# A change to a kernel

A Trainium2 kernel in raw Bass. Each change is traced through the code before it is run; then its result is given, and at the end why.

## The inputs

The reference program's inputs, by name, type and shape:

~~~text
L0_attn_x: float32 [4, 1024, 128]
L0_attn_qkv_w: float32 [384, 128]
L0_attn_temperature: float32 [16, 1, 1]
L0_attn_proj_w: float32 [128, 128]
L0_attn_proj_b: float32 [128]
L0_ffn_weight_q: int8 [128, 128]
L0_ffn_weight_scale: float32 [128]
L0_ffn_bias: float32 [128]
L1_attn_Wq: float32 [128, 128]
L1_attn_Wk: float32 [128, 128]
L1_attn_Wv: float32 [128, 128]
L1_attn_q_gamma: float32 [8]
L1_attn_q_beta: float32 [8]
L1_attn_k_gamma: float32 [8]
L1_attn_k_beta: float32 [8]
L1_attn_Wo: float32 [128, 128]
L1_attn_bo: float32 [128]
L1_ffn_w_gate: int32 [384, 128]
L1_ffn_w_up: int32 [384, 128]
L1_ffn_w_down: int32 [128, 384]
~~~

## The kernel

This version passes the check below. Parts that the changes do not touch are left out, as marked.

~~~python
from contextlib import ExitStack
import numpy as np
import concourse.bass as bass
from concourse import mybir
ALU = mybir.AluOpType
ACT = mybir.ActivationFunctionType
AX = mybir.AxisListType
F32 = mybir.dt.float32
F32R = mybir.dt.float32r
BF16 = mybir.dt.bfloat16
I32 = mybir.dt.int32
I8 = mybir.dt.int8
P = 128
B, S, C = 4, 1024, 128
H, D = 16, 8
GH = 4
GB = H // GH
HR = P // GH
SR = HR // 2
HALF = 512
NH2 = S // HALF
KT = S // P
TC = HALF // P
NCH = B * S // HALF
HID = 384
NJ = HID // P
PARTS = 2
PRODUCTS = PARTS * PARTS
SLOTS = 3
PS = 8
KB = 4
VB = 4
BK = HALF // 32
ACC, SIDE = 6, 7
LN_EPS = 1e-5
MAGIC = float(3 << 22)
RSQRT_SEED = 0x5F1FFFF9
RSQRT_STEP = 0.703952253
BOUND = 60.0
MARGIN = 1.01
NR = GH * TC
CHUNKS = [(0, 0), (0, 1), (0, 2), (0, 3), (1, 0), (0, 4), (1, 1), (0, 5),
          (1, 2), (0, 6), (1, 3), (0, 7), (1, 4), (1, 5), (1, 6), (1, 7)]
PASSES = [(layer, c // NH2, c % NH2, g) for layer, c in CHUNKS for g in range(GB)]
NP = len(PASSES)
def keys_of(layer, qh):
    return HALF * (qh + 1) if layer else S
# ... lines 48 to 69 left out
STEPS = []
# ... lines 71 to 73 left out
NS = len(STEPS)
HOLDS = [[s for s in range(NS) if p_ in [x[0] for x in STEPS[s][1]]] for p_ in range(NP)]
FIRST, LAST_STEP = [x[0] for x in HOLDS], [x[-1] for x in HOLDS]
STEPS = [(*x, FIRST[x[0]] == s, LAST_STEP[x[0]] == s) for s, x in enumerate(STEPS)]
MASKED = [2 * sum(x[3] for x in STEPS[:s + 1]) for s in range(NS)]
def passes_of(layer, c):
    return [p for p, (l, b, qh, g) in enumerate(PASSES) if (l, b * NH2 + qh) == (layer, c)]
def first_slot(p):
    return (2 * FIRST[p] - 3) // 2 if p else 0
LN_UNITS = [("dve", n, 0) for n in ("ln_stats", "ln_aggr", "ln_rs1", "ln_rs2", "ln_out")]
QKT = [("pe", "qkT", 1), ("pe", "qkT", 0)]
PREP = [("pe", "qkv", t) for t in range(TC)] + \
       [("dve", n, 0) for n in ("square", "norms", "rs1", "rs2", "scale")] + QKT
MID = LN_UNITS + \
# ... lines 88 to 92 left out
LAST = LN_UNITS + [("pe", "normT", 0)] + \
# ... lines 94 to 96 left out
CONSTS = [("dve", "weights", 0), ("dve", "centre", 0), ("dve", "rot", 0), ("dve", "rot", 1)]
UNITS = {"prep": PREP, "mid": MID, "last": LAST, "consts": CONSTS}
def lane(name, c):
    return "mid" if (name, c) == ("last", NCH - 2) else name
def norm_number(name, c):
    return c + 1 if name == "mid" or c < NCH - 2 else NCH + 1 if c == NCH - 2 else NCH - 1
TANH_AT = 2
FIRST_KEYS = [("prep", 1, "pe", "firstT", 1), ("prep", 1, "dve", "scale_k", 0), ("prep", 1, "pe", "qkT", 1), ("prep", 1, "dve", "scale_q", 0), ("prep", 1, "pe", "qkT", 0)]
def lanes():
    unit = lambda name, c: [(name, c, *u) for u in UNITS[name]]
    turns = []
    for p in range(1, NP, 2):
        turns.append((None, p, "dve", "turn", p))
        if PASSES[p][3] == GB - 1 and p < NP - 1:
            turns += [(None, p, "dve", "yT", p), (None, p, "pe", "proj", p)]
    return {"p": FIRST_KEYS + [u for c in range(2, NCH) for u in unit("prep", c)],
            "m": [u for c in range(NCH) for u in unit("mid", c)] + unit("last", NCH - 2),
            "l": [u for c in range(NCH - 2) for u in unit("last", c)],
            "c": unit("consts", 0), "t": turns}
ORDER = """
# ... lines 117 to 138 left out
def side_order():
    left = {k: iter(x) for k, x in lanes().items()}
    slots = ORDER.split()
    assert len(slots) == NS + 1
    order = [[next(left[k]) for k in x if k in left] for x in slots]
    assert all(next(x, None) is None for x in left.values())
    return order, {s for s, x in enumerate(slots) if "<" in x}, {s for s, x in enumerate(slots) if "|" in x}
SIDE_ORDER, FRONT, BETWEEN = side_order()
def number_fills():
    out, n = {}, 0
    for name, c, e, what, k in [x for items in SIDE_ORDER for x in items]:
        if e == "pe":
            out[name, c, what, k] = n
            n += 1
    return out
FILL = number_fills()
def slot_of(name, c, what, k):
    for s, items in enumerate(SIDE_ORDER):
        for x in items:
            if (x[0], x[1], x[3], x[4]) == (name, c, what, k):
                return s
    assert (name, c) in (("prep", 0), ("prep", 1), ("last", NCH - 1)), (name, c, what, k)
    return -1 if name == "prep" else NS + 1
def check_order():
    for p, (layer, b, qh, g) in enumerate(PASSES):
        job = ("prep", "mid")[layer]
        if p >= GB:
            for c in range(b * NH2, b * NH2 + (NH2 if layer == 0 else qh + 1)):
                assert slot_of(job, c, "qkT", 0) < first_slot(p) - 1, (p, c)
        for c in range((b + 2) * NH2, min((b + 3) * NH2, NCH)):
            assert slot_of(job, c, "qkv", TC - 1) > LAST_STEP[p - VB] + 4 if p >= VB else True, (p, c)
    outs = [slot_of("last", c, "ln_out_y", 1) for c in range(NCH)]
    assert outs == sorted(outs), outs
check_order()
class Chain:
    def __init__(self, eng, sem):
        self.eng, self.sem, self.n = eng, sem, 0
    def step(self, ins):
        self.n += 1
        ins.then_inc(self.sem, 1)
        return self.n
    def need(self):
        self.eng.wait_ge(self.sem, self.n)
    def link(self, ins):
        self.step(ins)
        self.need()
def bc(ap, shape):
    return ap.to_broadcast(shape)
def rsqrt_first(v, ch, y, x, t):
    ch.link(v.tensor_scalar(y.bitcast(I32), x.bitcast(I32), -0.5, float(RSQRT_SEED), ALU.mult, ALU.add))
    ch.link(v.scalar_tensor_tensor(out=t, in0=y, scalar=-RSQRT_STEP, in1=y, op0=ALU.mult, op1=ALU.mult))
    ch.link(v.tensor_tensor(t, t, x, ALU.mult))
    ch.link(v.scalar_tensor_tensor(out=y, in0=t, scalar=RSQRT_STEP * 2.38924456, in1=y, op0=ALU.add, op1=ALU.mult))
def rsqrt_second(v, ch, y, x, t):
    root = 0.375 ** 0.5
    ch.link(v.scalar_tensor_tensor(out=t, in0=y, scalar=root, in1=y, op0=ALU.mult, op1=ALU.mult))
    ch.link(v.tensor_tensor(t, t, x, ALU.mult))
    ch.link(v.scalar_tensor_tensor(out=t, in0=t, scalar=-1.25 / root, in1=t, op0=ALU.add, op1=ALU.mult))
    ch.link(v.scalar_tensor_tensor(out=y, in0=t, scalar=1.875, in1=y, op0=ALU.add, op1=ALU.mult))
def program(nc, a, ctx):
    sb = lambda n, s, d: ctx.enter_context(nc.sbuf_tensor(n, s, d))
    sem = lambda n: ctx.enter_context(nc.semaphore(n))
    parts_dram = nc.dram_tensor("parts_scratch", (2, 2, B, GB * P, S), F32, kind="Internal").ap()
    shift_dram = nc.dram_tensor("shift_scratch", (GH * PARTS, HALF), F32, kind="Internal").ap()
# ... lines 203 to 222 left out
    k_st = sb("k_st", [P, KB, S], F32R)
# ... lines 224 to 239 left out
    warm = sb("warm", [P, HALF], BF16)
    job = {}
    for name in ("prep", "mid"):
        job[name] = {
            "qkv": sb(f"{name}_qkv", [P, TC, 3 * C], F32),
            "qk": sb(f"{name}_qk", [P, TC, 2 * C], F32), "st": sb(f"{name}_st", [P, 3, TC * 32], F32),
            "part": sb(f"{name}_part", [P, 2, PARTS, HALF], F32R),
        }
# ... lines 248 to 269 left out
    gate_sb = sb("gate_sb", [P, 2, HALF], F32)
    ps = ctx.enter_context(nc.psum_tensor("ps", [P, 8, HALF], F32))
    acc, side = ps[:, ACC, :], ps[:, SIDE, :]
    FIRST_BANK, V_BANK = (5, 4), 5
    side_b = side.bitcast(BF16)[:, 0:HALF]
    def slot(k):
        q = k % SLOTS
        return ps[:, 2 * q:2 * q + 2, :]
    w_in, small_in, late_in = sem("w_in"), sem("small_in"), sem("late_in")
    x_first_in, x_rest_in = sem("x_first_in"), sem("x_rest_in")
    pool_consts, flags_made, late_consts = sem("pool_consts"), sem("flags_made"), sem("late_consts")
    rows_in = [sem(f"rows_in{n}") for n in range(KB)]
    second_rows_in = sem("second_rows_in")
    v_in, more_v_in = sem("v_in"), sem("more_v_in")
    scores_ready = sem("scores_ready")
    probs_ready = sem("probs_ready")
    masked = sem("masked")
    sums_ready = sem("sums_ready")
    sums_turned = sem("sums_turned")
    side_filled, side_read = sem("side_filled"), sem("side_read")
    x_in = [sem(f"x_in{n}") for n in range(2)]
    warm_ready, head_qkv, norms_ready = sem("warm_ready"), sem("head_qkv"), sem("norms_ready")
    tcol_made, first_scaled, first_turned = sem("tcol_made"), sem("first_scaled"), sem("first_turned")
    first_signed, first_made, head_high = sem("first_signed"), sem("first_made"), sem("head_high")
# ... lines 294 to 298 left out
    qkv_copied = sem("qkv_copied")
    v_stored = named("v_stored")
    qk_ready = named("qk_ready")
    parts_ready = sem("parts_ready")
    parts_out = {n: [sem(f"{n}_{x}_out") for x in ("q", "k")] for n in job}
    second_k_out = sem("second_k_out")
    own = {n: sem(f"{n}_own") for n in ("prep", "mid", "last", "turn")}
    xq_ready = sem("xq_ready")
    bias_added = sem("bias_added")
    attn_ready, norm_ready = sem("attn_ready"), {n: sem(f"{n}_norm") for n in tok}
    tanh_ready, out_ready, y_out = sem("tanh_ready"), sem("out_ready"), sem("y_out")
    row_scores, row_read, shift_made = sem("row_scores"), sem("row_read"), sem("shift_made")
    shiftT_ps, shift_copied, shift_own = sem("shiftT_ps"), sem("shift_copied"), sem("shift_own")
    shift_out, shift_in = sem("shift_out"), sem("shift_in")
    POOL_CONSTS = 11
    HEAD_SQUARES = 2
    WARM = 8
    NLATE = 9
    layer_job = ("prep", "mid")
    buffers = lambda name, c: job["mid" if (name, c) == ("prep", 1) else name]
    PAIR = 2 * P
    pair = lambda h: slice(h * PAIR, (h + 1) * PAIR)
    tiles = lambda h: slice(2 * h, 2 * h + 2)
    TURN_BANK, DOWN_BANK = (4, 5), (ACC, SIDE, 0, 1)
    HOLD = (5, 18, 2, 2, 6)
    th_of = lambda j: th[:, 0, :] if j == 0 else th_end[j - 1]
    tiles_of = lambda c: slice((c % NH2) * TC, (c % NH2 + 1) * TC)
    def chunks_needed(layer, b, qh):
        return b * NH2 + (NH2 if layer == 0 else qh + 1)
    def first_rows(eng, p, u, dst, y):
        part = job["prep"]["part"][p * HR:(p + 1) * HR, u, y % PARTS if u else y // PARTS, :]
        eng.dma_start(dst[y:P:PRODUCTS, p, 0:HALF].bitcast(F32), part.bitcast(F32)).then_inc(rows_in[p], 16)
    def parts_sent(eng, name, u, n):
        pools = (name, u) == ("prep", 1) and n > 1
        eng.wait_ge(parts_out[name][u], 16 * PARTS * (n - pools))
        if pools:
            eng.wait_ge(second_k_out, 16 * PARTS)
    def wait_copied(eng, name, c):
        if (name, c) in (("prep", 0), ("prep", 1)):
            eng.wait_ge(qkv_copied, c + 1)
        else:
            eng.wait_ge(side_read, FILL[name, c, "qkv", TC - 1] + 1)
    def send_parts(eng, name, c, u):
        if (name, c) == ("prep", 0):
            eng.wait_ge(parts_ready, 2 - u)
        else:
            eng.wait_ge(side_read, FILL[name, c, "qkT", u] + 1)
        view = parts_dram[layer_job.index(name), u, c // NH2].rearrange("(r y) s -> r y s", y=PRODUCTS)
        for p in range(PARTS):
            y = slice(p, PRODUCTS, PARTS) if u else slice(p * PARTS, (p + 1) * PARTS)
            eng.dma_start(view[:, y, (c % NH2) * HALF:(c % NH2 + 1) * HALF],
                         bc(buffers(name, c)["part"][:, u, p, :].bitcast(F32).unsqueeze(1), [P, PARTS, HALF])
                         ).then_inc(second_k_out if (name, c, u) == ("prep", 1, 1) else parts_out[name][u], 16)
    block = ctx.enter_context(nc.Block())
    @block.sync
    def _(sp):
        def load_x(c):
            if c >= 2:
                wait_copied(sp, "prep", c - 2)
            sp.dma_start(xT[:, c % 2, :], a["xT"][:, c * HALF:(c + 1) * HALF]).then_inc(x_in[c % 2], 16)
        def rows(p, u, dst, cols, done):
            layer, b, qh, g = PASSES[p]
            sp.dma_start(dst.bitcast(F32), parts_dram[layer, u, b, g * P:(g + 1) * P, cols]).then_inc(done, 16)
        def load_rows(p):
            layer, b, qh, g = PASSES[p]
            for u in range(2):
                parts_sent(sp, layer_job[layer], u, chunks_needed(layer, b, qh))
            if p >= KB:
                sp.wait_ge(scores_ready, 2 * (LAST_STEP[p - KB] + 1))
            keys = keys_of(layer, qh)
            rows(p, 1, k_st[:, p % KB, 0:keys], slice(0, keys), rows_in[p % KB])
            rows(p, 0, q_st[:, p % KB, :], slice(qh * HALF, (qh + 1) * HALF), rows_in[p % KB])
        def store_parts(name, c, u):
            send_parts(sp, name, c, u)
        def store_out(c):
            if c == NCH - 1:
                for h in range(2):
                    sp.wait_ge(*((out_act, 1) if h else (out_ready, c + 1)))
                    sp.dma_start(a["out"][c * HALF + h * PAIR:c * HALF + (h + 1) * PAIR, :].rearrange("(t p) c -> p t c", p=P),
                                 yo[:, tiles(h), :]).then_inc(y_out, 16)
                return
            sp.wait_ge(out_ready, c + 1)
            sp.dma_start(a["out"][c * HALF:(c + 1) * HALF, :].rearrange("(t p) c -> p t c", p=P), yo[:]).then_inc(y_out, 16)
# ... lines 382 to 384 left out
        for dst, src in ((w_qkv[1], a["w1_qkv"]),
                         (w_out[:, 0, :], a["w0_proj"]), (w_out[:, 1, :], a["w1_out"]),
                         (w_ffn8[:], a["w0_ffn"]), (w_hid_i[:, 0, :], a["w_gate"]),
                         (w_hid_i[:, 1, :], a["w_up"]),
                         (w_hid_i[:, 2, :].rearrange("p (j c) -> p j c", j=NJ),
                          a["w_down"].rearrange("(j p) c -> p j c", p=P)),
                         (vecs[:].rearrange("p n c -> p (n c)"), a["vecs"].partition_broadcast(P)),
                         (rope[:].rearrange("p t a d -> p t (a d)"), a["rope"].rearrange("(t p) a -> p t a", p=P))):
            sp.dma_start(dst, src).then_inc(late_in, 16)
        load_x(2)
        for u, dst in ((1, k_st), (0, q_st)):
            for low in range(PARTS):
                sp.wait_ge(*((parts_ready, 2 - u) if low else (head_high, 2 - u)))
                for y in range(PRODUCTS):
                    if (y % PARTS if u else y // PARTS) == low:
                        first_rows(sp, 1, u, dst, y)
        sp.wait_ge(flags_made, 1)
        far_scores = sp.value_load(far_any[0:1, 0:1], min_val=0, max_val=1)
        sp.wait_ge(side_read, FILL["prep", 1, "qkT", 1] + 1)
        for y in range(PRODUCTS):
            sp.dma_start(k_st[y:P:PRODUCTS, 1, HALF:S].bitcast(F32),
                         job["mid"]["part"][HR:2 * HR, 1, y % PARTS, :].bitcast(F32)).then_inc(second_rows_in, 16)
        store_parts("prep", 0, 1)
        store_parts("prep", 0, 0)
        store_parts("prep", 1, 0)
        def shift_rows(p):
            sp.wait_ge(shift_copied, p + 1)
            sp.dma_start(shift_dram.rearrange("r (t q) -> (r t) q", q=P), shiftT[:]).then_inc(shift_out, 16)
            sp.wait_ge(shift_out, p * 16 + 16)
            for h in range(GH):
                sp.dma_start(shift_st[h * HR:h * HR + PARTS, p % 2, :].bitcast(F32),
                             shift_dram[h * PARTS:(h + 1) * PARTS, :]).then_inc(shift_in, 16)
        todo = [(first_slot(p), 0, "shifts", p, None) for p in range(NP)]
        for p in range(2, NP):
# ... lines 419 to 431 left out
        def steps(shifted):
            for _, _, what, n, u in todo:
# ... lines 434 to 438 left out
                elif what == "x_all":
                    sp.dma_start(x_all[:, n, :, :], a["x"][n * HALF:(n + 1) * HALF, :]
                                 .rearrange("(t p) c -> p t c", p=P)).then_inc(x_rest_in if n else x_first_in, 16)
                elif what == "x":
                    load_x(n)
# ... lines 444 to 456 left out
    def _(pool):
        g_ = nc.gpsimd
        g_.memset(ident[:], 0.0).then_inc(pool_consts, 1)
        pool.wait_ge(pool_consts, 1)
        g_.affine_select(out=ident[:], in_=ident[:], compare_op=ALU.not_equal, fill=1.0, base=0,
                         pattern=[[-1, P]], channel_multiplier=1).then_inc(pool_consts, 1)
        g_.memset(v_st[:, 0], 0.0).then_inc(pool_consts, 1)
        pool.wait_ge(pool_consts, 3)
        g_.memset(v_st[:, 0, :, :, D:D + 1], 1.0).then_inc(pool_consts, 1)
        def store_v(name, c):
            wait_copied(pool, name, c)
            g_.tensor_copy(v_all[:, layer_job.index(name), c // NH2 % 2, tiles_of(c), :],
                           buffers(name, c)["qkv"][:, :, 2 * C:3 * C]).then_inc(v_stored[name], 1)
        def copy_v(p, t):
            layer, b, qh, g = PASSES[p]
            return g_.tensor_copy(v_st[:, p % VB, t, :, p % 2 * SR:p % 2 * SR + D], v_all[:, layer, b % 2, t, g * GH * D:(g + 1) * GH * D]
                                  .rearrange("p t (h d) -> p t h d", d=D))
        def load_v(p):
            layer, b, qh, g = PASSES[p]
            if p >= VB:
                pool.wait_ge(sums_ready, LAST_STEP[p - VB] + 1)
            pool.wait_ge(v_stored[layer_job[layer]], chunks_needed(layer, b, qh))
            copy_v(p, slice(0, keys_of(layer, qh) // P)).then_inc(v_in, 1)
        def add_bias(p):
            layer, b, qh, g = PASSES[p]
            c = b * NH2 + qh
            if p == GB - 1:
                pool.wait_ge(late_in, 16 * NLATE)
                pool.wait_ge(x_first_in, 16)
            elif p == 2 * GB - 1:
                pool.wait_ge(x_rest_in, 16 * (NCH - 1))
            if layer:
                pool.wait_ge(side_filled, FILL["mid", c, "normT", 0] + 1)
            g_.tensor_tensor(x_all[:, c, :, :], x_all[:, c, :, :], bc(vecs[:, 3 * layer, :].unsqueeze(1), [P, TC, C]),
                             ALU.add).then_inc(bias_added, 1)
        def mask(s):
            for pr in range(2):
                k = 2 * s + pr
                pool.wait_ge(probs_ready, k + 1)
                for x, kt, lo, at, n in STEPS[s][1]:
                    block_ = probs[:, k % PS, :, at:at + P]
                    op = g_.affine_select(out=block_, in_=block_, compare_op=ALU.is_ge, fill=0.0, base=0,
                                          pattern=[[0, 2], [1, P]], channel_multiplier=-1)
                op.then_inc(masked, 1)
        pool.wait_ge(qkv_copied, 1)
        pool.sem_inc(v_stored["prep"], 1)
        pool.wait_ge(pool_consts, 4)
        copy_v(0, slice(0, TC)).then_inc(v_in, 1)
        store_v("prep", 1)
        pool.wait_ge(v_stored["prep"], 2)
        copy_v(0, slice(TC, KT)).then_inc(more_v_in, 1)
        g_.memset(v_st[:, 1:VB], 0.0).then_inc(pool_consts, 1)
        g_.memset(future[:], 0.0).then_inc(pool_consts, 1)
        pool.wait_ge(pool_consts, 6)
        g_.memset(v_st[:, 1:VB:2, :, :, SR + D:SR + D + 1], 1.0).then_inc(pool_consts, 1)
        g_.memset(v_st[:, 2, :, :, D:D + 1], 1.0).then_inc(pool_consts, 1)
        g_.affine_select(out=future[:], in_=future[:], compare_op=ALU.is_ge, fill=-1e38, base=0,
                         pattern=[[-1, P]], channel_multiplier=1).then_inc(pool_consts, 1)
        g_.tensor_copy(ident_b[:], ident[:]).then_inc(pool_consts, 1)
        pool.wait_ge(pool_consts, 10)
        g_.memset(shift_parts[:].bitcast(F32), 0.0).then_inc(pool_consts, 1)
        g_.memset(ones_st[:].bitcast(F32), 1.0).then_inc(pool_consts, 1)
        todo = [(slot_of("prep", 1, "qkT", 1) + 1, 0, "send", 1)] + [(s + 1, 0, "mask", s) for s in range(NS) if STEPS[s][3]]
        for p in range(1, NP):
            layer, b, qh, g = PASSES[p]
            got = [slot_of(layer_job[layer], c, "qkv", TC - 1) for c in range(chunks_needed(layer, b, qh))]
            todo.append((max([LAST_STEP[p - VB] + 3 if p >= VB else 0] + [s + 1 for s in got]), 2, "load", p))
        for name in job:
            for c in range(2 if name == "prep" else 0, NCH):
                todo.append((slot_of(name, c, "qkv", TC - 1) + 1, 1, name, c))
        todo += [(FIRST[p - 1], 3, "bias", p) for p in range(GB - 1, NP, GB)]
        todo.sort(key=lambda x: x[:2])
# ... lines 529 to 540 left out
    def _(act):
        def tanh(c, j):
            act.wait_ge(side_read, FILL["last", c, "gate", j] + 1)
            nc.scalar.activation(th[:, j % 2, :], gate_sb[:, j % 2, :], ACT.Tanh, scale=0.5 / 127).then_inc(tanh_ready, 1)
        def head():
            act.dma_start(w_cols[:, 0:3 * C + 6], a["w0_qkv"]).then_inc(w_in, 16)
            act.dma_start(small[:], a["small"].partition_broadcast(P)).then_inc(small_in, 16)
            def square(n, src, sums_):
                if n:
                    act.wait_ge(norms_ready, n)
                nc.scalar.activation(squares, src, ACT.Square, accum_out=sums_).then_inc(norms_ready, 1)
            act.wait_ge(head_qkv, 1)
            for t in range(TC):
                square(t, ps[:, ACC, t * P:(t + 1) * P], job["prep"]["st"][:, 0, 2 * t:2 * t + 1])
            act.wait_ge(head_qkv, 3)
            nc.scalar.activation(v_all[:, 0, 0, tiles_of(0), :], ps[:, V_BANK, :].rearrange("p (t c) -> p t c", t=TC),
                                 ACT.Copy).then_inc(qkv_copied, 1)
            for t in range(TC):
                act.wait_ge(head_qkv, 4 + t)
                for u in range(2 if t < HEAD_SQUARES else 0):
                    square(TC + 2 * t + u, ps[:, t, u * C:(u + 1) * C], job["mid"]["st"][:, 0, 2 * t + u:2 * t + u + 1])
                if t == HEAD_SQUARES:
                    act.wait_ge(tcol_made, 1)
                    for u in (1, 0):
                        act.wait_ge(first_turned, 2 - u)
                        nc.scalar.activation(first_sign[:, u, :], ps[:, FIRST_BANK[u], :], ACT.Copy,
                                             scale=(sign_q, sign_k)[u]).then_inc(first_signed, 1)
                op = nc.scalar.activation(job["mid"]["qkv"][:, t, :], ps[:, t, 0:3 * C], ACT.Copy)
            op.then_inc(qkv_copied, 1)
        head()
        for s in range(NS):
            p, tiles_, w, m, first, last = STEPS[s]
            for pr in range(2):
                k = 2 * s + pr
                act.wait_ge(scores_ready, k + 1)
                nc.scalar.activation(probs[:, k % PS, :, 0:w], slot(k)[:, :, 0:w], ACT.Exp).then_inc(probs_ready, 1)
            for name, c, e, what, j in SIDE_ORDER[s - TANH_AT] if s >= TANH_AT else []:
                if what == "gate":
                    tanh(c, j)
        for s in range(NS, NS + TANH_AT + 1):
            for name, c, e, what, j in SIDE_ORDER[s - TANH_AT]:
                if what == "gate":
                    tanh(c, j)
        def scaled(t, dst, src):
            return nc.scalar.activation(dst, src, ACT.Identity,
                                        bias=tok["last"]["st"][:, 3, t:t + 1], scale=tok["last"]["st"][:, 2, t:t + 1])
# ... lines 587 to 589 left out
        for h in range(2):
            act.wait_ge(end_turned, h + 1)
            nc.scalar.activation(yTp[:, 0, pair(h)], ps[:, TURN_BANK[h], 0:PAIR], ACT.Copy).then_inc(end_high, 1)
        for j in range(NJ):
            act.wait_ge(end_filled, 2 * j + 1)
# ... lines 595 to 601 left out
    def _(pe):
        mm, tp = nc.tensor.matmul, nc.tensor.transpose
        def turn4(src, dst, idn):
            for t in range(TC):
                last_ = tp(dst[:, t * P:(t + 1) * P], src(t), idn[:])
            return last_
        def hold(n, bank):
            for _ in range(n):
                mm(ps[:, bank, :], warm[:, 0:P], warm[:], start=True, stop=True)
        def quarters(dst, src, w, first=True, last=True):
            for n in range(P // HR):
                row = slice(n * HR, (n + 1) * HR)
                last_ = mm(dst[row, :], src[:, row], w, start=first, stop=last)
            return last_
        def down(k):
            for j in range(NJ):
                last_ = quarters(side[:, k * P:(k + 1) * P], hT[:, j, k * P:(k + 1) * P], w_down[:, j * P:(j + 1) * P],
                                 j == 0, j == NJ - 1)
            return last_
        def end():
# ... lines 622 to 627 left out
            for h in range(2):
                pe.wait_ge(end_attn, h + 1)
                for t in range(2 * h, 2 * h + 2):
                    mm(ps[:, t, 0:P], attn[:, t * P:(t + 1) * P], w_out[:, 1, :], start=False, stop=True).then_inc(end_proj, 1)
            hold(HOLD[1], TURN_BANK[0])
            for t in range(TC):
# ... lines 634 to 644 left out
            for u in range(2):
                part(u, 0, 1).then_inc(end_filled, 1)
            for j in range(1, NJ):
                for u in range(2):
                    part(u, j, 0)
                    part(u, j, 1).then_inc(end_filled, 1)
            residual = lambda t: mm(ps[:, DOWN_BANK[t], 0:P], ident[:], tok["last"]["y1"][:, t, :], start=True, stop=False)
            for t in range(2):
# ... lines 653 to 664 left out
        def stage(name, c, what, k):
            fill = FILL[name, c, what, k]
            pe.wait_ge(*((side_read, fill) if fill else (parts_ready, 2)))
            if what == "proj":
                layer, b, qh, g = PASSES[k]
# ... lines 670 to 696 left out
                    last_ = mm(side, w_hid[:, 0 if what == "gate" else 1, k * P:(k + 1) * P], yTp[:, n, :],
                               start=(n == 0), stop=(n == PARTS - 1))
            elif what == "down":
                last_ = down(k)
            last_.then_inc(side_filled, 1)
        def scores(k, shifted):
            s, tiles_ = k // 2, STEPS[k // 2][1]
            for p in dict.fromkeys(x[0] for x in tiles_):
                if k % 2 == 0 and FIRST[p] == s:
                    pe.wait_ge(*((first_made, 2) if not p else (rows_in[p % KB], 32 * (p // KB + 1) + {0: -32, 1: 32 * PRODUCTS - 32}.get(p % KB, 0))))
                    if shifted:
                        shifts(p)
            if k % 2 == 0 and tiles_[0][0:2] == (0, TC):
                pe.wait_ge(side_read, FILL["prep", 1, "firstT", 1] + 1)
            if k % 2 == 0 and tiles_[0][0:2] == (1, TC):
                pe.wait_ge(second_rows_in, 16 * PRODUCTS)
            if k >= SLOTS:
                pe.wait_ge(probs_ready, k - SLOTS + 1)
            for p, kt, lo, at, n in tiles_:
                for e in range(2):
                    h = k % 2 * 2 + e
                    row = slice(h * HR, (h + 1) * HR)
                    last_ = mm(slot(k)[:, e, at:at + n], k_st[row, p % KB, kt * P:(kt + 1) * P],
                               q_st[row, p % KB, lo:HALF], start=True, stop=not shifted)
                    if shifted:
                        row = slice(h * HR, h * HR + PARTS)
                        last_ = mm(slot(k)[:, e, at:at + n], ones_st[row, :], shift_st[row, p % 2, lo:HALF], start=False, stop=True)
            last_.then_inc(scores_ready, 1)
        def sums(s):
            _, tiles_, w, m, _, _ = STEPS[s]
            for p in dict.fromkeys(x[0] for x in tiles_):
                if FIRST[p] == s:
                    pe.wait_ge(v_in, p + 1)
                    if p and p % 2 == 0:
                        pe.wait_ge(sums_turned, p // 2)
            if not s:
                pe.wait_ge(parts_ready, 2)
            if tiles_[0][0:2] == (0, TC):
                pe.wait_ge(more_v_in, 1)
            if m:
                pe.wait_ge(masked, MASKED[s])
            else:
                pe.wait_ge(probs_ready, 2 * s + 2)
            for x, (p, kt, lo, at, n) in enumerate(tiles_):
                for h in range(GH):
                    last_ = mm(acc[HR * h:HR * (h + 1), lo:HALF], v_st[:, p % VB, kt, h, :],
                               probs[:, (2 * s + h // 2) % PS, h % 2, at:at + n], start=FIRST[p] == s and p % 2 == 0 and x == 0,
                               stop=LAST_STEP[p] == s and p % 2 == 1 and x == len(tiles_) - 1, skip_group_check=True)
            last_.then_inc(sums_ready, 1)
        def shifts(p):
            layer, b, qh, g = PASSES[p]
            k = 2 * FIRST[p]
            if k:
                pe.wait_ge(probs_ready, k)
            if p == 0:
                pe.wait_ge(side_read, FILL["prep", 1, "firstT", 1] + 1)
            elif p == 1:
                pe.wait_ge(second_rows_in, 16 * PRODUCTS)
            if p == 0:
                pe.wait_ge(pool_consts, POOL_CONSTS + 1)
            for r in range(NR):
                h, t = divmod(r, TC)
                if p * NR + r >= 2:
                    pe.wait_ge(row_read, p * NR + r - 1)
                keys = qh * HALF + (t + 1) * P if layer else S
                row = slice(h * HR, (h + 1) * HR)
                for kh in range(-(-keys // HALF)):
                    w = min(HALF, keys - kh * HALF)
                    last_ = mm(ps[:, 2 * (r % 2) + kh, 0:w], q_st[row, p % KB, t * P:(t + 1) * P],
                               k_st[row, p % KB, kh * HALF:kh * HALF + w], start=True, stop=True)
                last_.then_inc(row_scores, 1)
            pe.wait_ge(shift_made, p + 1)
            tp(ps[:, 4, 0:P], shift_parts[:].bitcast(F32).rearrange("p z h a t -> p (z h a t)"), ident[:]).then_inc(shiftT_ps, 1)
            pe.wait_ge(shift_in, 64 * (p + 1))
        def keep_warm(n, bank):
            for _ in range(n):
                mm(ps[:, bank, :], warm[:, 0:P], warm[:], start=True, stop=True)
        pe.wait_ge(warm_ready, 1)
        keep_warm(WARM, 0)
        pe.wait_ge(w_in, 16)
        pe.wait_ge(x_in[0], 16)
        for n, bank in enumerate((ACC, SIDE, V_BANK)):
            for t in range(TC):
                last_ = mm(ps[:, bank, t * P:(t + 1) * P], xT[:, 0, t * P:(t + 1) * P], w_qkv[0][:, n * C:(n + 1) * C],
                           start=True, stop=True)
            last_.then_inc(head_qkv, 1)
        pe.wait_ge(x_in[1], 16)
        for t in range(TC):
            mm(ps[:, t, 0:3 * C], xT[:, 1, t * P:(t + 1) * P], w_qkv[0], start=True, stop=True).then_inc(head_qkv, 1)
        pe.wait_ge(pool_consts, 2)
        pe.wait_ge(qkv_copied, 1)
        for u in (1, 0):
            pe.wait_ge(first_scaled, 2 - u)
            for t in range(TC):
                last_ = tp(ps[:, FIRST_BANK[u], t * P:(t + 1) * P], first_qk[:, t, u, :, :].rearrange("p f y -> p (f y)"), ident[:])
            last_.then_inc(first_turned, 1)
        pe.wait_ge(flags_made, 1)
        far_scores = pe.value_load(far_any[0:1, 0:1], min_val=0, max_val=1)
        pe.wait_ge(qkv_copied, 2)
        def head_turn(u):
            pe.wait_ge(qk_ready["prep"], 2 - u)
            turn4(lambda t: job["prep"]["qk"][:, t, u * C:(u + 1) * C], ps[:, ACC + u, :], ident).then_inc(head_turned, 1)
        def steps(shifted):
            if shifted:
                head_turn(1)
                head_turn(0)
# ... lines 803 to 805 left out
            for k in range(SLOTS):
                scores(k, shifted)
            if not shifted:
                head_turn(1)
                head_turn(0)
            for s in range(NS + 1):
                for k in (2 * s + 3, 2 * s + 4):
                    if k < 2 * NS:
                        scores(k, shifted)
                    if k % 2 and s in BETWEEN:
                        sums(s - 1)
                if s and s not in FRONT and s not in BETWEEN:
                    sums(s - 1)
                for name, c, e, what, k in SIDE_ORDER[s]:
                    if e == "pe" and not (shifted and (name, c, e, what, k) in FIRST_KEYS):
                        stage(name, c, what, k)
                if s in FRONT:
                    sums(s - 1)
            end()
# ... lines 825 to 829 left out
    def _(dve):
# ... lines 831 to 835 left out
        def first_consts():
            v.memset(warm[:], 0.0).then_inc(warm_ready, 1)
            ch = cc
            dve.wait_ge(w_in, 16)
# ... lines 840 to 847 left out
            ch.link(ts(gb[:, :, 0, :], gb[:, :, 0, :], float(D) ** -0.5, None, ALU.mult))
        def flags(part):
            ch = cc
            m = cst[:, 0, :]
# ... lines 852 to 892 left out
        side_t = side.rearrange("p (t c) -> p t c", t=TC)
        def layernorm(name, what, src, dst, done=None):
            ch, s_, bn = chain[name], tok[name]["st"], tok[name]["bn"]
            if what == "ln_stats":
# ... lines 897 to 1052 left out
        def read(name, c, what, k):
# ... lines 1054 to 1078 left out
            elif what == "qkv":
                if k == 0 and c:
                    dve.wait_ge(v_stored[name], c)
                if k == 0 and (name, c) == ("mid", 0):
                    dve.wait_ge(v_stored["prep"], 2)
                v.tensor_copy(job[name]["qkv"][:, k, :], side[:, 0:3 * C]).then_inc(side_read, 1)
                if k == TC - 1:
                    got()
# ... lines 1087 to 1090 left out
            elif what == "qkT":
                part, ch = buffers(name, c)["part"], chain[name]
                if k == 1 and c and (name, c) != ("prep", 1):
                    for u in range(2):
                        parts_sent(dve, name, u, c)
                if k == 1 and (name, c) == ("mid", 0):
                    for u in range(2):
                        parts_sent(dve, "prep", u, 2)
                    dve.wait_ge(second_rows_in, 16 * PRODUCTS)
                if k == 1 and (name, c) == ("prep", 2):
                    dve.wait_ge(rows_in[1], 32 * PRODUCTS)
                if name == "prep" and k == 0:
                    ch.link(ts(part[:, 0, 0, :], side, tcol, None, ALU.mult))
                    stt(out=part[:, 0, 1, :], in0=side, scalar=tcol, in1=part[:, 0, 0, :].bitcast(F32), op0=ALU.mult,
                        op1=ALU.subtract).then_inc(side_read, 1)
                else:
                    ch.link(v.tensor_copy(part[:, k, 0, :], side))
                    tt(part[:, k, 1, :], side, part[:, k, 0, :].bitcast(F32), ALU.subtract).then_inc(side_read, 1)
            elif what == "gate":
                v.tensor_copy(gate_sb[:, k % 2, :], side).then_inc(side_read, 1)
# ... lines 1111 to 1120 left out
        def shifts(p):
            layer, b, qh, g = PASSES[p]
            ch = shift_chain
            if p == 0:
                dve.wait_ge(pool_consts, POOL_CONSTS + 1)
            for r in range(NR):
                h, t = divmod(r, TC)
                dve.wait_ge(row_scores, p * NR + (r + 1))
                keys = qh * HALF + (t + 1) * P if layer else S
                row = ps[:, 2 * (r % 2):2 * (r % 2) + 2, :].rearrange("p a s -> p (a s)")
                if layer:
                    ch.link(tt(row[:, keys - P:keys], row[:, keys - P:keys], future[:], ALU.add))
                v.tensor_reduce(row_max[:, h, t:t + 1], row[:, 0:keys], AX.X, ALU.max,
                                negate=True).then_inc(row_read, 1)
            dve.wait_ge(row_read, (p + 1) * NR)
            m = row_max[:]
            ch.link(v.tensor_copy(shift_parts[:, 0, :, 0, :], m))
            tt(shift_parts[:, 0, :, 1, :], m, shift_parts[:, 0, :, 0, :].bitcast(F32),
               ALU.subtract).then_inc(shift_made, 1)
            dve.wait_ge(shiftT_ps, p + 1)
            ch.link(v.tensor_copy(shiftT[:], ps[0:GH * PARTS * TC, 4, 0:P]))
            dve.sem_inc(shift_copied, 1)
        def units(items):
            for name, c, e, what, k in items:
                read(name, c, what, k) if e == "pe" else piece(name, c, what, k)
        def head():
            ch, part, qk = chain["prep"], job["prep"]["part"], job["prep"]["qk"]
            per = lambda c, k: buffers("prep", c)["st"][:, k, 0:2 * TC].rearrange("p (t u) -> p t u", u=2)
            by_t = lambda x: x.rearrange("p (t c) -> p t c", t=TC)
            roots = lambda c: [rows_norm("prep", c, what) for what in ("rs1", "rs2")]
            dve.wait_ge(head_qkv, 2)
            bn, mv, mean2 = tok["last"]["bn"], tok["last"]["st"][:, 0, :], tok["last"]["st"][:, 1, 0:TC]
            mean, var = mv[:, 0:2 * TC:2], mv[:, 1:2 * TC:2]
            for t in range(TC):
                ch.step(v.bn_stats(bn[:, t, :], by_t(side)[:, t, :]))
            ch.need()
            for t in range(TC):
                ch.step(v.bn_aggr(mv[:, 2 * t:2 * t + 2], bn[:, t, :]))
            ch.need()
            ch.link(stt(out=mean2, in0=mean, scalar=float(C), in1=mean, op0=ALU.mult, op1=ALU.mult))
            ch.link(stt(out=per(0, 0)[:, :, 1], in0=var, scalar=float(C), in1=mean2, op0=ALU.mult, op1=ALU.add))
            dve.wait_ge(norms_ready, TC)
            roots(0)
            for u in (1, 0):
                op = tt(first_qk[:, :, u, :, :], by_t(ps[:, ACC + u, :])[:, :, 0:HR].unsqueeze(3).to_broadcast([P, TC, HR, PRODUCTS]),
                        per(0, 1)[:, :, u].unsqueeze(2).unsqueeze(3).to_broadcast([P, TC, HR, PRODUCTS]), ALU.mult)
                op.then_inc(first_scaled, 1)
            flags(1)
            for u, dst in ((1, k_st[:, 0, 0:HALF]), (0, q_st[:, 0, :])):
                dve.wait_ge(first_signed, 2 - u)
                stt(out=dst, in0=ps[:, FIRST_BANK[u], :], scalar=(low_q, low_k)[u], in1=first_sign[:, u, :].bitcast(F32),
                    op0=ALU.mult, op1=ALU.add).then_inc(first_made, 1)
            for u in (1, 0):
                tt(qk[:, :, u * C:(u + 1) * C], by_t(ps[:, ACC + u, :]), bc(per(0, 1)[:, :, u].unsqueeze(2), [P, TC, C]),
                   ALU.mult).then_inc(qk_ready["prep"], 1)
            dve.wait_ge(head_turned, 1)
            v.tensor_copy(part[:, 1, 0, :], side).then_inc(head_high, 1)
            dve.wait_ge(head_high, 1)
            tt(part[:, 1, 1, :], side, part[:, 1, 0, :].bitcast(F32), ALU.subtract).then_inc(parts_ready, 1)
            dve.wait_ge(head_turned, 2)
            ts(part[:, 0, 0, :], acc, tcol, None, ALU.mult).then_inc(head_high, 1)
            dve.wait_ge(head_high, 2)
            stt(out=part[:, 0, 1, :], in0=acc, scalar=tcol, in1=part[:, 0, 0, :].bitcast(F32), op0=ALU.mult,
                op1=ALU.subtract).then_inc(parts_ready, 1)
            dve.wait_ge(qkv_copied, 2)
            late = slice(HEAD_SQUARES, TC)
            wide = lambda x: x.rearrange("p t (u c) -> p t u c", u=2)
            rest = job["mid"]["sq"][:, late, :]
            ch.link(tt(rest, job["mid"]["qkv"][:, late, 0:2 * C], job["mid"]["qkv"][:, late, 0:2 * C], ALU.mult))
            ch.link(v.tensor_reduce(per(1, 0)[:, late, :], wide(rest), AX.X, ALU.add))
            dve.wait_ge(norms_ready, TC + 2 * HEAD_SQUARES)
            roots(1)
            tt(first_qk[:, :, 1, :, :], job["mid"]["qkv"][:, :, C:C + HR].unsqueeze(3).to_broadcast([P, TC, HR, PRODUCTS]),
               per(1, 1)[:, :, 1].unsqueeze(2).unsqueeze(3).to_broadcast([P, TC, HR, PRODUCTS]), ALU.mult).then_inc(first_scaled, 1)
        first_consts()
        flags(0)
# ... lines 1197 to 1199 left out
        def steps(shifted):
            for s in range(NS + 1):
                if shifted:
                    for p in range(NP):
                        if first_slot(p) == s:
                            shifts(p)
                units([x for x in SIDE_ORDER[s] if x not in FIRST_KEYS])
            end()
# ... lines 1208 to 1216 left out
def rope_table():
    pos = np.arange(S, dtype=np.float32)[:, None]
    di = np.arange(0, D, 2, dtype=np.float32) / np.float32(D)
    theta = pos * np.exp(-di * np.float32(np.log(10000.0)), dtype=np.float32)
    cos = np.repeat(np.cos(theta), 2, axis=1)
    sin = np.repeat(np.sin(theta), 2, axis=1)
    sin[:, :D // 2] *= -1
    return np.ascontiguousarray(np.concatenate([cos, sin], axis=1), dtype=np.float32)
def low_and_sign():
    y = np.arange(P) % PRODUCTS
    low = np.stack([y // PARTS, y % PARTS]).astype(np.float32)
    return np.stack([low[0], 1 - 2 * low[0], low[1], 1 - 2 * low[1]], axis=1)
def rows_by_pass(w):
    return w.reshape(GB, GH, D, C).transpose(1, 0, 2, 3).reshape(P, C)
def kernel(**inputs):
# ... lines 1232 to 1251 left out
    a = {k: nc.dram_tensor("in_" + k, v.shape, mybir.dt.from_np(v.dtype), kind="ExternalInput").ap() for k, v in arrays.items()}
    a["out"] = nc.dram_tensor("out", (B * S, C), F32, kind="ExternalOutput").ap()
# ... lines 1254 to 1258 left out
~~~

## The check

Each version is built for the chip and then run in the instruction-level simulator with its race detector on. The run must end, and the outputs must be finite and agree with the reference within bounds. A version can fail by a data race, a semaphore race, a deadlock, NaN or inf, wrong values, a read of memory that it has not written, or a refusal by the build. The simulator fills memory that was never written with NaN and refuses most reads of bytes that still belong to an earlier tile.

## Change 1, to the kernel above

~~~diff
--- before.py
+++ after.py
@@ -312,7 +312,7 @@
     shift_out, shift_in = sem("shift_out"), sem("shift_in")
     POOL_CONSTS = 11
     HEAD_SQUARES = 2
-    WARM = 8
+    WARM = (8, 3, 26, (4, 5, 7))
     NLATE = 9
     layer_job = ("prep", "mid")
     buffers = lambda name, c: job["mid" if (name, c) == ("prep", 1) else name]
@@ -393,7 +393,7 @@
             sp.dma_start(dst, src).then_inc(late_in, 16)
         load_x(2)
         for u, dst in ((1, k_st), (0, q_st)):
-            for low in range(PARTS):
+            for low in range(PARTS - u):
                 sp.wait_ge(*((parts_ready, 2 - u) if low else (head_high, 2 - u)))
                 for y in range(PRODUCTS):
                     if (y % PARTS if u else y // PARTS) == low:
@@ -498,13 +498,6 @@
                     op = g_.affine_select(out=block_, in_=block_, compare_op=ALU.is_ge, fill=0.0, base=0,
                                           pattern=[[0, 2], [1, P]], channel_multiplier=-1)
                 op.then_inc(masked, 1)
-        pool.wait_ge(qkv_copied, 1)
-        pool.sem_inc(v_stored["prep"], 1)
-        pool.wait_ge(pool_consts, 4)
-        copy_v(0, slice(0, TC)).then_inc(v_in, 1)
-        store_v("prep", 1)
-        pool.wait_ge(v_stored["prep"], 2)
-        copy_v(0, slice(TC, KT)).then_inc(more_v_in, 1)
         g_.memset(v_st[:, 1:VB], 0.0).then_inc(pool_consts, 1)
         g_.memset(future[:], 0.0).then_inc(pool_consts, 1)
         pool.wait_ge(pool_consts, 6)
@@ -516,6 +509,16 @@
         pool.wait_ge(pool_consts, 10)
         g_.memset(shift_parts[:].bitcast(F32), 0.0).then_inc(pool_consts, 1)
         g_.memset(ones_st[:].bitcast(F32), 1.0).then_inc(pool_consts, 1)
+        pool.wait_ge(qkv_copied, 1)
+        pool.sem_inc(v_stored["prep"], 1)
+        pool.wait_ge(pool_consts, POOL_CONSTS + 1)
+        copy_v(0, slice(0, TC)).then_inc(v_in, 1)
+        store_v("prep", 1)
+        pool.wait_ge(v_stored["prep"], 2)
+        copy_v(0, slice(TC, KT)).then_inc(more_v_in, 1)
+        pool.wait_ge(parts_ready, 1)
+        for y in range(1, PRODUCTS, PARTS):
+            first_rows(pool, 1, 1, k_st, y)
         todo = [(slot_of("prep", 1, "qkT", 1) + 1, 0, "send", 1)] + [(s + 1, 0, "mask", s) for s in range(NS) if STEPS[s][3]]
         for p in range(1, NP):
             layer, b, qh, g = PASSES[p]
@@ -772,7 +775,7 @@
             for _ in range(n):
                 mm(ps[:, bank, :], warm[:, 0:P], warm[:], start=True, stop=True)
         pe.wait_ge(warm_ready, 1)
-        keep_warm(WARM, 0)
+        keep_warm(WARM[0], 0)
         pe.wait_ge(w_in, 16)
         pe.wait_ge(x_in[0], 16)
         for n, bank in enumerate((ACC, SIDE, V_BANK)):
@@ -783,6 +786,7 @@
         pe.wait_ge(x_in[1], 16)
         for t in range(TC):
             mm(ps[:, t, 0:3 * C], xT[:, 1, t * P:(t + 1) * P], w_qkv[0], start=True, stop=True).then_inc(head_qkv, 1)
+        keep_warm(WARM[1], FIRST_BANK[1])
         pe.wait_ge(pool_consts, 2)
         pe.wait_ge(qkv_copied, 1)
         for u in (1, 0):
@@ -790,6 +794,8 @@
             for t in range(TC):
                 last_ = tp(ps[:, FIRST_BANK[u], t * P:(t + 1) * P], first_qk[:, t, u, :, :].rearrange("p f y -> p (f y)"), ident[:])
             last_.then_inc(first_turned, 1)
+        for n in range(WARM[2]):
+            mm(ps[:, n % TC, 3 * C:HALF], warm[:, 0:P], warm[:, 0:P], start=True, stop=True)
         pe.wait_ge(flags_made, 1)
         far_scores = pe.value_load(far_any[0:1, 0:1], min_val=0, max_val=1)
         pe.wait_ge(qkv_copied, 2)
@@ -812,6 +818,9 @@
                 for k in (2 * s + 3, 2 * s + 4):
                     if k < 2 * NS:
                         scores(k, shifted)
+                    if k in WARM[3]:
+                        pe.wait_ge(parts_ready, 1)
+                        keep_warm(2, SIDE)
                     if k % 2 and s in BETWEEN:
                         sums(s - 1)
                 if s and s not in FRONT and s not in BETWEEN:
~~~

### Trace

1. Hunks in the diff's order:
- `WARM` becomes `(8, 3, 26, (4, 5, 7))`.
- SP's `first_rows` loop runs `range(PARTS - u)`, so for u=1 only low=0. It touches `k_st`, `rows_in[1]` and `parts_ready`.
- The Pool block with `copy_v(0, ...)` and `store_v("prep", 1)` moves after the last two `pool_consts` memsets. Its wait becomes `POOL_CONSTS + 1`.
- Pool gains `wait_ge(parts_ready, 1)` and `first_rows(pool, 1, 1, k_st, y)` for y=1,3.
- PE runs `keep_warm(WARM[0], 0)`, still 8.
- PE adds 3 warm matmuls into bank `FIRST_BANK[1]` = 4.
- PE adds 26 matmuls into banks `n % TC` = 0..3, columns 384:512.
- PE adds `wait_ge(parts_ready, 1)` and 2 matmuls into `SIDE` (bank 7) after the scores of k = 4, 5 and 7.

2. Row DMAs: are all four u=1 rows still sent, and counted once? On SP, low=0 selects y%2==0, so y=0,2 go after `head_high >= 1`. Pool sends y=1,3, which read `part[HR:2*HR, 1, 1, :]`. DVE writes that with `.then_inc(parts_ready, 1)`, its first increment, and Pool waits for 1. For u=0, SP sends y=0,1 then 2,3 as before. The total on `rows_in[1]` is 8 x 16 = 128. PE for p=1 waits 32*1 + 32*4 - 32 = 128, and DVE before prep 2 waits 128. Every wait is for the full total, so which queue adds first does not matter. The bitcasts give F32 to F32, no cast. Closed.

3. Pool constants: count the increments. ident memset 1, select 2, v_st[0] 3, ones 4, v_st[1:] 5, future 6, ones 7 and 8, select 9, ident_b 10, shift_parts 11, ones_st 12. The wait is 11 + 1 = 12, all already issued on Pool. `copy_v(0)` writes columns 0:D of v_st[0], which increment 3 zeroed, so the old wait for 4 is covered. The inner waits for 6 and 10 are met by earlier Pool instructions.

4. Could the moved block or the Pool wait deadlock? `parts_ready` 1 needs `head_turned` 1, which PE gives in `head_turn(1)` after scores 0..2. Those need `first_made`, not `v_in`. The first use of `v_in` is in `sums(0)`, at s=1. The k=4 warm wait for `parts_ready >= 1` comes after both `head_turn` calls. In the not-shifted branch no printed cycle forms.

5. The 3 matmuls in bank 4: who else uses it? PE transposes first_qk u=1 into it next, on the same queue, and ACT reads it only after `first_turned >= 1`. The Trainium skill's PSUM page has matmuls complete in program order, so the transposes land last. `warm` was written before `warm_ready`. Operands are BF16 [128,128] and [128,512], output 512 fp32, one bank. Clean.

6. The 26 matmuls: is anyone in banks 0..3 then? PE issues them straight after the second `first_turned`. The wait `qkv_copied >= 2` stands after them. ACT at t=2 waits `first_turned` 1 and 2, scales both FIRST_BANK tiles, and only then runs `activation(job["mid"]["qkv"][:, t, :], ps[:, t, 0:3 * C], ACT.Copy)` for t=2 and t=3. So ACT reads banks 2 and 3 after the event that releases PE's writes to them.
The matmul n=2 writes `ps[:, 2, 384:512]` and n=3 `ps[:, 3, 384:512]`. The columns are disjoint from 0:384, so no value is damaged by address. The banks and all quadrants are the same. The Trainium skill's "PSUM — Partial Sum Buffer" page says a TensorE write and a ScalarE read in one bank and quadrant collide even at disjoint columns, and that such readers mostly get wrong data. No semaphore separates them. This is a bank conflict that the printed waits leave open.

7. The SIDE matmuls at k=4: s=0, after scores(4). DVE read `side` for part[:,1,0] and part[:,1,1]; the latter increments `parts_ready` to 1, and PE waits for 1. The remaining head reads are of `acc`, bank 6. At this trip no stage has been issued in the not-shifted branch. Closed for k=4.

8. The SIDE matmuls at k=5 (s=1) and k=7 (s=2): could a fill still be unread? The text of `ORDER` is left out, but a bound follows from printed waits. Pass 0 has layer 0 and uses key tiles 0..7. If steps take them one at a time, four of pass 0 and four of pass 1 in turn, tile `(0, TC)` is step 8, so k=16, issued at s=6 (the building of STEPS is left out). `scores(16)` then waits `side_read >= FILL["prep", 1, "firstT", 1] + 1`. The stages of slot s are issued after scores 2s+3 and 2s+4, so firstT must be issued in one of slots 0 to 5, or PE would wait on itself.

9. So firstT's fill precedes the k=7 warm matmuls on PE only if it is in slot 0 or 1. What orders DVE's read of that fill before them? `keep_warm(2, SIDE)` waits only `parts_ready >= 1`, satisfied since the head. `scores(5)`, `scores(6)` and `scores(7)` wait for `probs_ready`; `sums` waits for `v_in`, `sums_turned`, `parts_ready`, `masked`, `more_v_in` or `probs_ready`. None is `side_read`. A wait that does cover the read is in `scores(16)`, after the k=7 matmuls. A further stage in between would wait for firstT's read, but would then itself leave an unread fill in the bank.

10. Does firstT use bank 7? The bodies of `stage` and `read` are partly left out. The protocol printed is `side_filled` / `side_read`, with fill 0 waiting for `parts_ready` 2, which is how bank 7 is guarded. The warm matmuls have start=True and cover all 512 columns with zeros from `warm`. If firstT is in bank 7 and in slot 0 or 1 of the not-shifted branch, DVE's read and PE's write touch the same bytes unordered, and the keys of chunk 1 may become zeros. The `parts_ready` wait guards only the head's read.

11. Weighing: Pool and SP changes hold, and bank 4 holds. One unordered PSUM pair remains, and perhaps a second. The earliest is PE's write to banks 2 and 3 beside ACT's copies. The byte-overlapping one would be the SIDE write at k=5 or k=7 beside DVE's side read, resting on hidden lines for the bank name, the step order and firstT's slot. Wrong values could follow from the second, but the race detector should report an unordered access first. The forecast is a data race.

Verdict before the run: it fails with a data race (chance of passing: 10 in 100).

### Result

The version failed with a data race.

~~~text
PsumBankConflict: PSUM bank conflict (core 0): PE WRITE(ps) and the earlier Activation READ(ps) both use PSUM bank 0, partitions 0-31, and nothing orders them: the earlier instruction is Activation instruction #10 and engine PE is only synchronized with Activation instructions through #7.
Prior Instruction I-2185 : ACT Activation out=[dt.float32@mid_qkv_set:[[1536, 128], [1, 384]]] in=[dt.float32@ps_set:[[4096, 128], [1, 384]], 0, 1, 0] func=ActivationFunctionType.Copy 
Current Instruction I-3905 :  PE Matmult out=[dt.float32@ps_set+384:[[4096, 128], [1, 128]]] in=[dt.bfloat16@warm_set:[[512, 128], [1, 128]], dt.bfloat16@warm_set:[[512, 128], [1, 128]]] start_tensor_calc=True stop_tensor_calc=True tile_size=(128, 128) tile_position=(0, 0) 
~~~

## Trying a fix

Step 6 found this fault; the message shows it first at bank 0, `n=0`. ACT #10 is the `t=0` copy; `qkv_copied >= 1` covers only #7. The writes need the existing `qkv_copied >= 2` wait. SIDE, steps 8 to 10, may need `side_read` for every fill issued.

~~~diff
--- before.py
+++ after.py
@@ -795,9 +795,9 @@
                 last_ = tp(ps[:, FIRST_BANK[u], t * P:(t + 1) * P], first_qk[:, t, u, :, :].rearrange("p f y -> p (f y)"), ident[:])
             last_.then_inc(first_turned, 1)
-        for n in range(WARM[2]):
-            mm(ps[:, n % TC, 3 * C:HALF], warm[:, 0:P], warm[:, 0:P], start=True, stop=True)
         pe.wait_ge(flags_made, 1)
         far_scores = pe.value_load(far_any[0:1, 0:1], min_val=0, max_val=1)
         pe.wait_ge(qkv_copied, 2)
+        for n in range(WARM[2]):
+            mm(ps[:, n % TC, 3 * C:HALF], warm[:, 0:P], warm[:, 0:P], start=True, stop=True)
         def head_turn(u):
             pe.wait_ge(qk_ready["prep"], 2 - u)
@@ -820,5 +820,6 @@
                         scores(k, shifted)
                     if k in WARM[3]:
-                        pe.wait_ge(parts_ready, 1)
+                        fills = {x for items in SIDE_ORDER[:s] + [FIRST_KEYS] * shifted for x in items if x[2] == "pe"}
+                        pe.wait_ge(*((side_read, len(fills)) if fills else (parts_ready, 1)))
                         keep_warm(2, SIDE)
                     if k % 2 and s in BETWEEN:
~~~

ACT's last copy gives `qkv_copied` 2, so its reads of banks 0 to 3 precede the 26 matmuls, as they already precede `scores(0)`. The SIDE wait covers every fill from earlier slots, plus `FIRST_KEYS` when shifted. The risk is a deadlock if DVE's read needs `sums(s - 1)`, or a shifted fill order unlike the one likely in the left-out lines. At slots 1 and 2 neither looks probable, so a pass is expected. Chance of passing: 82 in 100.

The patched version stopped with an error in the simulator.

~~~text
RuntimeError: Attempt to update semaphore #109 rows_in1 in software dma but it must start at 0 and instead its value is 32
~~~

### A second try, on top of the first

The bank conflict no longer shows; the first try had not looked at the kind of DMA that adds to `rows_in[1]`. A DMA that Pool issues is a software DMA, and its semaphore must start at 0. The message reads 32: two of SP's row DMAs, 16 each, had landed before Pool's first. The change's `first_rows(pool, 1, 1, k_st, y)` set this off, because `first_rows` always increments `rows_in[p]`. Step 2 added up 8 x 16 = 128 over both issuers. A repair can give Pool's two DMAs their own semaphore, as `second_k_out` does for Pool's send. SP then adds 6 x 16 = 96, so the PE offset and the DVE wait drop by 32 and both engines also wait for 32 on the new one.

~~~diff
--- before.py
+++ after.py
@@ -281,4 +281,5 @@
     rows_in = [sem(f"rows_in{n}") for n in range(KB)]
     second_rows_in = sem("second_rows_in")
+    pool_rows_in = sem("pool_rows_in")
     v_in, more_v_in = sem("v_in"), sem("more_v_in")
     scores_ready = sem("scores_ready")
@@ -326,7 +327,7 @@
     def chunks_needed(layer, b, qh):
         return b * NH2 + (NH2 if layer == 0 else qh + 1)
-    def first_rows(eng, p, u, dst, y):
+    def first_rows(eng, p, u, dst, y, done=None):
         part = job["prep"]["part"][p * HR:(p + 1) * HR, u, y % PARTS if u else y // PARTS, :]
-        eng.dma_start(dst[y:P:PRODUCTS, p, 0:HALF].bitcast(F32), part.bitcast(F32)).then_inc(rows_in[p], 16)
+        eng.dma_start(dst[y:P:PRODUCTS, p, 0:HALF].bitcast(F32), part.bitcast(F32)).then_inc(done or rows_in[p], 16)
     def parts_sent(eng, name, u, n):
         pools = (name, u) == ("prep", 1) and n > 1
@@ -519,5 +520,5 @@
         pool.wait_ge(parts_ready, 1)
         for y in range(1, PRODUCTS, PARTS):
-            first_rows(pool, 1, 1, k_st, y)
+            first_rows(pool, 1, 1, k_st, y, pool_rows_in)
         todo = [(slot_of("prep", 1, "qkT", 1) + 1, 0, "send", 1)] + [(s + 1, 0, "mask", s) for s in range(NS) if STEPS[s][3]]
         for p in range(1, NP):
@@ -707,5 +708,7 @@
             for p in dict.fromkeys(x[0] for x in tiles_):
                 if k % 2 == 0 and FIRST[p] == s:
-                    pe.wait_ge(*((first_made, 2) if not p else (rows_in[p % KB], 32 * (p // KB + 1) + {0: -32, 1: 32 * PRODUCTS - 32}.get(p % KB, 0))))
+                    pe.wait_ge(*((first_made, 2) if not p else (rows_in[p % KB], 32 * (p // KB + 1) + {0: -32, 1: 32 * PRODUCTS - 32 - 16 * PARTS}.get(p % KB, 0))))
+                    if p == 1:
+                        pe.wait_ge(pool_rows_in, 16 * PARTS)
                     if shifted:
                         shifts(p)
@@ -1109,5 +1112,6 @@
                     dve.wait_ge(second_rows_in, 16 * PRODUCTS)
                 if k == 1 and (name, c) == ("prep", 2):
-                    dve.wait_ge(rows_in[1], 32 * PRODUCTS)
+                    dve.wait_ge(rows_in[1], 32 * PRODUCTS - 16 * PARTS)
+                    dve.wait_ge(pool_rows_in, 16 * PARTS)
                 if name == "prep" and k == 0:
                     ch.link(ts(part[:, 0, 0, :], side, tcol, None, ALU.mult))
~~~

Only Pool's two DMAs touch `pool_rows_in`, so it starts at 0 and ends at 32. PE waits 96 on `rows_in[1]` for pass 1 and 128 for pass 5, whose load adds 32, so later counts follow. DVE guards the source rows with both semaphores. The risks are a left-out wait that still expects 128, and a race or deadlock around the SIDE matmuls, which the stop may have hidden. Neither looks likely from the printed lines. Chance of passing: 80 in 100.

The patched version passed the check.

The run confirms the moved warm matmuls and `pool_rows_in` together; nothing was run on a chip. The patch cures both reported faults. It gives up the overlap of the 26 matmuls with ACT's copies, since PE now waits for the last one first. The `side_read` wait was never tested alone and may be more order than needed. Its `FIRST_KEYS` count guesses at left-out lines.

## Why change 1 failed

In the kernel before the change PE wrote nothing to banks 0 to 3 between the chunk 1 matmuls and `qkv_copied >= 2`, and that wait protected them. The wait on `first_scaled` adds no more: it brings only `norms_ready >= TC`, ACT's first four squares.

The deciding rule is by bank, not address. The message states it, and by the page that step 6 names a TensorE write and a ScalarE read in one bank and quadrant collide even at disjoint columns, so a chip could be harmed too, if the two accesses overlap in time.

The second fault has its own rule: a semaphore that a software DMA increments must be 0 at that DMA's first use. The second message states it, and the Trainium skill's DMA page asks for a dedicated semaphore that is 0 at first use. Before the change SP alone sent the pass 1 rows, so `rows_in[1]` had no software DMA on it.

The trace in hindsight. Step 6 decided it: unordered warm matmuls beside ACT's copies.

Step 11 is false: "The earliest is PE's write to banks 2 and 3". It is n=0 in bank 0 against the t=0 copy; step 6 examined only t=2 and t=3. Step 11's "Pool and SP changes hold" is false as well.

Step 2's total of 128 recounts, but its conclusion, "Closed", is false. SP's increments came first, and the software DMA was refused for that. The count was right; the kind of DMA behind each increment was not asked about.

Steps 8 to 10 rested on left-out `STEPS`, `ORDER`, `stage` and `read`. The patched version keeps `(4, 5, 7)` in `WARM` but adds a `side_read` wait before the SIDE matmuls.

To carry over. When filler matmuls are added to PSUM columns that look unused, list every other engine that may still read or write each bank in the same quadrants, starting with the first trip, and find the wait before the filler that covers that access. When a DMA moves to Pool, check also that its semaphore is still 0 at that DMA's first use.
